# A change to a kernel

A Trainium2 kernel in raw Bass. Each change is traced through the code before it is run; then its result is given, and at the end why.

## The inputs

From the reference program:

~~~python
kernel_name = 'mk_xattn_seq_d4_seqx_r8_592f67'
~~~

The reference program's inputs, by name, type and shape:

~~~text
x: float32 [32, 64, 256]
ctx_2048: float32 [32, 64, 256]
mask_BxS2_ik0: int32 [32, 64]
mask_BxS2_bf1: bool [32, 64]
L0_xattn_ln1_scale: float32 [256]
L0_xattn_ln1_offset: float32 [256]
L0_xattn_wq1: float32 [256, 2048]
L0_xattn_bq1: float32 [2048]
L0_xattn_wk1: float32 [256, 2048]
L0_xattn_bk1: float32 [2048]
L0_xattn_wv1: float32 [256, 2048]
L0_xattn_bv1: float32 [2048]
L0_xattn_wo1: float32 [2048, 256]
L0_xattn_bo1: float32 [256]
L0_xattn_bias_k1: float32 [1, 1, 16, 128]
L0_xattn_bias_v1: float32 [1, 1, 16, 128]
L0_xattn_ln2_scale: float32 [256]
L0_xattn_ln2_offset: float32 [256]
L0_xattn_wq2: float32 [256, 2048]
L0_xattn_bq2: float32 [2048]
L0_xattn_wk2: float32 [256, 2048]
L0_xattn_bk2: float32 [2048]
L0_xattn_wv2: float32 [256, 2048]
L0_xattn_bv2: float32 [2048]
L0_xattn_wo2: float32 [2048, 256]
L0_xattn_bo2: float32 [256]
L0_xattn_bias_k2: float32 [1, 1, 16, 128]
L0_xattn_bias_v2: float32 [1, 1, 16, 128]
L0_xattn_ln_mlp_scale: float32 [256]
L0_xattn_ln_mlp_offset: float32 [256]
L0_xattn_w_fc1: float32 [256, 1024]
L0_xattn_b_fc1: float32 [1024]
L0_xattn_w_fc2: float32 [1024, 256]
L0_xattn_b_fc2: float32 [256]
L1_xattn_q_w: float32 [256, 256]
L1_xattn_q_b: float32 [256]
L1_xattn_kv_w: float32 [256, 512]
L1_xattn_kv_b: float32 [512]
L1_xattn_out_w: float32 [256, 256]
L1_xattn_out_b: float32 [256]
L1_xattn_postnorm_w: float32 [256]
L1_xattn_mlp_w1: float32 [256, 1024]
L1_xattn_mlp_b1: float32 [1024]
L1_xattn_mlp_w2: float32 [1024, 256]
L1_xattn_mlp_b2: float32 [256]
L2_xattn_ln1_w: float32 [256]
L2_xattn_ln1_b: float32 [256]
L2_xattn_q_w: float32 [256, 256]
L2_xattn_q_b: float32 [256]
L2_xattn_k_w: float32 [256, 256]
L2_xattn_k_b: float32 [256]
L2_xattn_v_w: float32 [256, 256]
L2_xattn_v_b: float32 [256]
L2_xattn_cproj_w: float32 [256, 256]
L2_xattn_cproj_b: float32 [256]
L2_xattn_ln2_w: float32 [256]
L2_xattn_ln2_b: float32 [256]
L2_xattn_fc_w: float32 [256, 1024]
L2_xattn_fc_b: float32 [1024]
L2_xattn_proj_w: float32 [1024, 256]
L2_xattn_proj_b: float32 [256]
L3_xattn_Wg: float32 [32, 64]
L3_xattn_bg: float32 [32]
L3_xattn_Wtheta: float32 [32, 64]
L3_xattn_btheta: float32 [32]
L3_xattn_Wphi: float32 [32, 64]
L3_xattn_bphi: float32 [32]
L3_xattn_Wz: float32 [64, 32]
L3_xattn_bz: float32 [64]
L3_xattn_gamma: float32 [64]
L3_xattn_beta: float32 [64]
~~~

## The kernel

This version passes the check below. Parts that the changes do not touch are left out, as marked.

~~~python
import math
from contextlib import ExitStack
import numpy as np
import concourse.bass as bass
from concourse import mybir
from concourse.alu_op_type import AluOpType as ALU
F32 = mybir.dt.float32
F32R = mybir.dt.float32r
I32 = mybir.dt.int32
U8 = mybir.dt.uint8
BF16 = mybir.dt.bfloat16
ACT = mybir.ActivationFunctionType
AX = mybir.AxisListType
P = 128
NB, SEQ, D = 32, 64, 256
TOK = NB * SEQ
TILES = TOK // P
KT = D // P
FF = 4 * D
FT = FF // P
CH = 512
NCH = TOK // CH
TPC = CH // P
BPC = CH // SEQ
# ... lines 25 to 27 left out
NHP = H0 // 2
STEPS = 2 * NHP * NCH
KEYS0 = SEQ + 1
CI = 32
PACK = 2048
PCOLS = PACK + 8
NPACK = 2 * NHP + 8
# ... lines 35 to 45 left out
ARENA = 12432
PJB = (0, 1, 2, 3)
ROWS = ("bo1", "bo2", "b_fc2", "out_b", "mlp_b2", "cproj_b", "proj_b", "bg")
class Steps:
    def __init__(self, sem, base):
        self.sem, self.base = sem, base
    def at(self, n):
        return n + (self.base + 1)
class Stage:
    def __init__(self, sem, ahead):
        self.sem, self.total, self.ahead = sem, ahead, ahead
# ... lines 57 to 60 left out
def build(nc, wpack, ctxT, ctx_tok, x_in, mask1, mask2, cols_in, rows_in, vb_in, out, spill):
    ctx = ExitStack()
    with ctx:
        def sb(name, cols, dt=F32):
            return ctx.enter_context(nc.sbuf_tensor(name, [P, cols], dt))
        def semaphore(name):
# ... lines 67 to 76 left out
        def cut(t, k):
            return t.rearrange("p (k n) -> p k n", k=k)
# ... lines 79 to 82 left out
        x_sb = cut(sb("x_sb", TILES * D)[:, :], TILES)
        ch = [sb(f"ch{i}", 2 * KT * TOK, F32R)[:, :] for i in range(2)]
        cT, hT = ([cut(t[:, s * KT * TOK:(s + 1) * KT * TOK], KT) for t in ch] for s in range(2))
        W = [[sb(f"W{b}{i}", PACK, F32R)[:, :] for i in range(2)] for b in range(2)]
        raw = sb("raw", PCOLS)
        hbias = [sb(f"hbias{b}", 8)[:, :] for b in range(2)]
        cols = sb("cols", NCOL)
        rows = cut(sb("rows", len(ROWS) * D)[:, :], len(ROWS))
# ... lines 91 to 95 left out
        ps = ctx.enter_context(nc.psum_tensor("ps", [P, 8, 512], F32))
# ... lines 97 to 106 left out
        def row(name):
            return rows[:, ROWS.index(name), :]
        ident = col("ident", 0, P)
        s_cols, s_rows, s_raw, s_vb, s_hb, s_mask, s_spill, s_back, s_out = (
            semaphore("s_" + s) for s in "cols rows raw vb hb mask spill back out".split())
# ... lines 112 to 114 left out
        def wait(e, sem, n):
            if n > 0:
                e.wait_ge(sem, n)
# ... lines 118 to 120 left out
        def split3(e, dst, lhs, rhs, start, stop):
            for n, (a, b) in enumerate(((0, 0), (0, 1), (1, 0))):
                last = e.matmul(dst, lhs[a], rhs[b], start=start and n == 0, stop=stop and n == 2,
                                skip_group_check=True)
            return last
        (w_used,) = (s.phase(NPACK) for s in stages("", 0, "w_used"))
        (w_lo,) = stages("pool", 2, "w_lo")
        (v_diff,) = stages("pool", 2, "v_diff")
        w_lo, v_diff = (s.phase(NPACK) for s in (w_lo, v_diff))
        NPAIR = 2 * NHP
        hb_ok = semaphore("hb_ok")
        F_PIECES = 4
        FIRST = (1, 2, 0, 3)
        (p_hi,) = (s.phase(NPACK) for s in stages("", 0, "p_hi"))
        f_hi, f_lo = (s.phase(NPACK * F_PIECES) for s in stages("", 0, "f_hi f_lo"))
        vraw = arena[:, ARENA - 4 * D:ARENA - 2 * D]
        vdiff = [arena[:, ARENA - (2 - b) * D:ARENA - (1 - b) * D] for b in range(2)]
        def two(t, h):
            return 2 * t + h + 1
        def pack_read(e, n):
            if n >= NPAIR:
                e.wait_ge(w_used.sem, w_used.at(n - NPAIR))
            elif n >= 0:
                e.wait_ge(a_wo, two(n * NCH + NCH - 1, 1))
        def pair_bias(e, n):
# ... lines 146 to 159 stand in the diff
        def quarter(k):
            return slice(k * PACK // F_PIECES, (k + 1) * PACK // F_PIECES)
        def first_act(e, i):
            a = quarter(FIRST[i])
            e.wait_ge(s_first[i], 16)
            e.activation(W[0][0][:, a], raw[:, a], ACT.Copy).then_inc(f_hi.sem, 1)
        def first_dve(e, i):
            a = quarter(FIRST[i])
            e.wait_ge(f_hi.sem, f_hi.at(i))
            e.tensor_tensor(W[0][1][:, a], raw[:, a], W[0][0][:, a].bitcast(F32), ALU.subtract).then_inc(f_lo.sem, 1)
            if i == F_PIECES - 1:
                e.wait_ge(f_lo.sem, f_lo.at(i))
                e.sem_inc(w_lo.sem, 1)
        def piece_act(e, n, nth, k):
            a = quarter(k)
            e.wait_ge(s_raw, n * 16)
            e.activation(W[n % 2][0][:, a], raw[:, a], ACT.Copy).then_inc(f_hi.sem, 1)
        def piece_dve(e, n, nth, k):
            a = quarter(k)
            e.wait_ge(f_hi.sem, f_hi.at(nth * F_PIECES + k))
            e.tensor_tensor(W[n % 2][1][:, a], raw[:, a], W[n % 2][0][:, a].bitcast(F32), ALU.subtract).then_inc(f_lo.sem, 1)
            if k == F_PIECES - 1:
                e.wait_ge(f_lo.sem, piece(nth, k))
                e.wait_ge(w_lo.sem, w_lo.at(n - 1))
                e.sem_inc(w_lo.sem, 1)
        def piece(nth, k):
            return f_lo.at(nth * F_PIECES + k)
        def sp_loads(e):
            x_tiles = x_in.rearrange("(t p) d -> p t d", p=P)
            ctx_cols = ctxT.rearrange("(k p) n -> p k n", p=P)
            def chunk_x(c):
                e.dma_start(x_sb[:, c * TPC:(c + 1) * TPC, :], x_tiles[:, c * TPC:(c + 1) * TPC, :]).then_inc(s_x[c], 16)
            def chunk_ctx(c):
                e.dma_start(ctxraw[:, :, c * CH:(c + 1) * CH], ctx_cols[:, :, c * CH:(c + 1) * CH]).then_inc(s_ctx[c], 16)
            def first(i):
                e.dma_start(raw[:, quarter(FIRST[i])], wpack[0, :, quarter(FIRST[i])]).then_inc(s_first[i], 16)
            chunk_x(0)
            e.dma_start(cols[:, :], cols_in[:, :]).then_inc(s_cols, 16)
            chunk_ctx(0)
            first(0)
            e.dma_start(raw[:, PACK:PCOLS], wpack[0, :, PACK:PCOLS]).then_inc(s_hb, 16)
            first(1)
            e.dma_start(vraw, vb_in[0, :].partition_broadcast(P)).then_inc(s_vb, 16)
            first(2)
# ... lines 204 to 215 stand in the diff
                e.dma_start(vraw, vb_in[bass.ds(n, 1), :].rearrange("a d -> (a d)").partition_broadcast(P)).then_inc(s_vb, 16)
            with e.Fori(NPAIR, NPACK) as n:
                e.wait_ge(w_lo.sem, w_lo.at(n - 1))
                e.dma_start(raw[:, :], wpack[bass.ds(n, 1), :, :].rearrange("a p n -> (a p) n")).then_inc(s_raw, 16)
        ATTEND = 2 * CH + 2 * BPC * KEYS0 + 2 * TPC * D + TPC * 2 * KEYS0 + 2 * TPC * P
        ctxraw = cut(arena[:, ATTEND:ATTEND + KT * TOK], KT)
        c_hi, c_lo = (s.phase(NCH * KT) for s in stages("", 0, "c_hi c_lo"))
        def context_act(e, c):
            a = slice(c * CH, (c + 1) * CH)
            e.wait_ge(s_ctx[c], 16)
            for k in range(KT):
                e.activation(cT[0][:, k, a], ctxraw[:, k, a], ACT.Copy).then_inc(c_hi.sem, 1)
        def context_dve(e, c):
            a = slice(c * CH, (c + 1) * CH)
            for k in range(KT):
                e.wait_ge(c_hi.sem, c_hi.at(c * KT + k))
                e.tensor_tensor(cT[1][:, k, a], ctxraw[:, k, a], cT[0][:, k, a].bitcast(F32), ALU.subtract).then_inc(c_lo.sem, 1)
# ... lines 233 to 241 left out
        vare, r0, ra, rb, rc, rstd, minus_half = (small[:, 40 + 4 * i:44 + 4 * i] for i in range(7))
        (s_small,) = (s.phase(1) for s in stages("", 0, "s_small"))
# ... lines 244 to 247 left out
        class Norm:
# ... lines 249 to 258 left out
            def split(self, e, c, l=0):
                e.wait_ge(self.s["lo"].sem, self.s["lo"].at(l * (NCH * KT) + c * KT + (KT - 1)))
# ... lines 261 to 283 left out
            def dve_x(self, e, c, l=0):
# ... lines 285 to 296 left out
                e.wait_ge(s["T"].sem, s["T"].at(g * KT - 1))
# ... lines 298 to 307 left out
            def dve_lo(self, e, c, l=0):
                for k in range(KT):
                    e.wait_ge(self.s["hi"].sem, self.s["hi"].at((l * NCH + c) * KT + k))
                    e.tensor_tensor(hT[1][:, k, bass.ds(c * CH, CH)], tn[:, k, :],
                                                      hT[0][:, k, bass.ds(c * CH, CH)].bitcast(F32), ALU.subtract).then_inc(self.s["lo"].sem, 1)
# ... lines 313 to 315 left out
            def pool_pow(self, e, c, l=0):
                g = l * NCH + c
                if self.kind != "none":
                    e.wait_ge(self.s["var"].sem, self.s["var"].at(g))
                    e.tensor_tensor(r0, vare, minus_half, ALU.pow).then_inc(self.s["pow"].sem, 1)
            def pool_row(self, e, c, row, l=0):
                g = l * NCH + c
                if row is not None:
                    e.wait_ge(self.s["x"].sem, self.s["x"].at(g))
                    settled(e)
                    xs = x_sb[:, bass.ds(c * TPC, TPC), :]
                    e.tensor_tensor(xs, xs, each(row, TPC), ALU.add).then_inc(self.x_plus.sem, 1)
            def pe(self, e, c, banks, l=0):
                g = l * NCH + c
                e.wait_ge(self.s["x"].sem, self.s["x"].at(g))
                e.wait_ge(self.s["ev"].sem, self.s["ev"].at(g * KT - 1))
                for k in range(KT):
                    for j in range(TPC):
                        ins = e.transpose(ps[:, banks[k], j * P:(j + 1) * P], xn[:, j, k * P:(k + 1) * P], ident)
                    ins.then_inc(self.s["T"].sem, 1)
# ... lines 336 to 339 left out
                ins.then_inc(self.s["T"].sem, 1)
# ... lines 341 to 343 left out
            def act_part(self, e, c, banks, part, l=0):
                s, g, k = self.s, l * NCH + c, part % KT
                if part < KT:
                    e.wait_ge(s["T"].sem, s["T"].at(g * KT + k))
                    e.wait_ge(s["lo"].sem, s["lo"].at(g * KT - 1))
                    settled(e)
                    e.activation(tn[:, k, :], ps[:, banks[k], :], ACT.Identity,
                                              bias=self.affine(l, KT + k), scale=self.affine(l, k)).then_inc(s["ev"].sem, 1)
                else:
                    e.wait_ge(s["ev"].sem, s["ev"].at(g * KT + k))
                    e.activation(hT[0][:, k, bass.ds(c * CH, CH)], tn[:, k, :], ACT.Copy).then_inc(s["hi"].sem, 1)
# ... lines 355 to 357 left out
        qs, ks, vs, sm, pts = got[0:2], *([cut(g, k) for g in got[a:b]] for a, b, k in ((2, 4, BPC), (4, 6, TPC), (6, 7, TPC), (7, 9, TPC)))
# ... lines 359 to 361 left out
        asum, arec = small[:, 96:96 + 2 * TPC], small[:, 112:112 + 2 * TPC]
        spare = small[:, 174:175]
        a_k, a_q, a_V, a_S, a_T, a_O, a_wo = (
            semaphore("a_" + s) for s in "keys queries values scores probsT heads out".split())
        a_ke, a_qe, a_exp, a_pt, a_oh = (
            semaphore("a_" + s) for s in "keys_copied queries_copied exp probs_copied heads_hi".split())
        a_kb, a_ve, a_mx, a_sub, a_sum, a_rec, a_nrm, a_ol, a_acc = (
            semaphore("a_" + s) for s in "bias_key values_copied max sub sum recip normed heads_lo added".split())
        pt_zero = semaphore("pt_zero")
        BS, BT, BO = (4, 5), 6, (7, 6)
        norm0 = Norm("layer", 1e-5, lambda l, j: col("ln1", l * 2 * KT + j), times=3)
        LAYER = NHP * NCH
        def key_slots(h):
            return slice(1 - h, 1 - h + SEQ)
# ... lines 376 to 385 stand in the diff
            else:
                e.wait_ge(w_lo.sem, w_lo.at(t // NCH))
# ... lines 388 to 404 stand in the diff
            e.wait_ge(a_kb, t // NCH + 1)
            for h in range(2):
                e.wait_ge(a_ke, two(t, h))
                e.wait_ge(a_qe, two(t, h))
                wait(e, a_sub, two(t - 1, h))
                for n in range(BPC):
                    r = n % 2 * SEQ
                    ins = e.matmul(ps[r:r + SEQ, BS[h], n // 2 * KEYS0:(n // 2 + 1) * KEYS0],
                                   qs[h][:, n * SEQ:(n + 1) * SEQ], ks[h][:, n, :], start=True, stop=True)
                ins.then_inc(a_S, 1)
        def pe_project(e, t, off, src, bank, h):
            c, w = t % NCH, W[t // NCH % 2]
            for k in range(KT):
                a = off + k * D + h * DH0
                ins = split3(e, ps[:, bank, :], [x[:, a:a + DH0] for x in w],
                             [x[:, k, c * CH:(c + 1) * CH] for x in src], k == 0, k == KT - 1)
            return ins
        def pe_values(e, t, j):
            c, w = t % NCH, W[t // NCH % 2]
            for i in range(2):
                a = (c * TPC + 2 * j + i) * P
                for k in range(KT):
                    ins = split3(e, ps[:, j, i * D:(i + 1) * D], [x[:, k, a:a + P] for x in cT],
                                 [x[:, (4 + k) * D:(5 + k) * D] for x in w], i == 0 and k == 0, k == KT - 1)
            ins.then_inc(a_V, 1)
        def pe_out(e, t, banks):
            w = W[t // NCH % 2]
            if t < NCH:
                pack_ready(e, t, 3)
            e.wait_ge(a_ol, two(t, 1))
            for j in range(2):
                for i in range(2):
                    a = (2 * j + i) * P
                    for h in range(2):
                        ins = split3(e, ps[:, banks[j], i * D:(i + 1) * D], [x[:, a:a + P] for x in oT[h]],
                                     [x[:, (6 + h) * D:(7 + h) * D] for x in w], i == 0 and h == 0, h == 1)
                ins.then_inc(a_wo, 1)
        def pe_transpose(e, t):
            e.wait_ge(a_nrm, t + 1)
            wait(e, a_ol, two(t - 1, 1))
            for n in range(TPC):
                ins = e.transpose(ps[:, BT, n * P:(n + 1) * P], sm[:, n, 1:1 + 2 * SEQ], ident)
            ins.then_inc(a_T, 1)
        def pe_heads(e, t):
            e.wait_ge(a_ve, two(t, 1))
            for h in range(2):
                e.wait_ge(a_pt, two(t, h if h == 0 else 1))
                wait(e, a_ol, two(t - 1, h))
                for n in range(TPC):
                    ins = e.matmul(ps[:, BO[h], n * P:(n + 1) * P], vs[t % 2][:, n, h * DH0:(h + 1) * DH0],
# ... lines 455 to 508 stand in the diff
            e.wait_ge(a_T, t + 1)
            src = cut(ps[:, BT, :], TPC)
            for h in range(2):
                wait(e, a_O, two(t - 1, h))
                own = src[h * SEQ:(h + 1) * SEQ]
                e.activation(pts[h][0:SEQ, :, 0:SEQ], own[:, :, 0:SEQ], ACT.Copy)
                e.activation(pts[h][SEQ:P, :, SEQ:P], own[:, :, SEQ:P], ACT.Copy).then_inc(a_pt, 1)
        def act_heads(e, t):
            wait(e, a_wo, two(t - 1, 1))
            for h in range(2):
# ... lines 519 to 530 stand in the diff
            for t in range(-1, STEPS):
                u = t + 1
                last = u == STEPS
                if t >= 0:
                    for h in range(2):
# ... lines 536 to 558 stand in the diff
                    act_probs(e, t)
                for h in range(2):
# ... lines 561 to 588 stand in the diff
            e.scalar_tensor_tensor(oT[h][1], ps[:, BO[h], :], head_col(t, 3, h), oT[h][0].bitcast(F32),
                                   ALU.add, ALU.subtract).then_inc(a_ol, 1)
        def dve_shift(e, t, h):
            cells = cut(ps[:, BS[h], 0:TPC * KEYS0], TPC)
            e.wait_ge(a_S, two(t, h))
            e.tensor_reduce(amax[h], cells, axis=AX.X, op=ALU.max).then_inc(a_mx, 1)
            e.wait_ge(a_mx, two(t, h))
            wait(e, a_T, t)
            e.tensor_tensor(sm[:, :, h * KEYS0:(h + 1) * KEYS0], cells, many(amax[h], KEYS0), ALU.subtract).then_inc(a_sub, 1)
        def dve_scale(e, t):
            e.wait_ge(a_exp, two(t, 1))
            e.tensor_reduce(asum, sm.rearrange("p n (h k) -> p (n h) k", h=2), axis=AX.X, op=ALU.add).then_inc(a_sum, 1)
# ... lines 601 to 606 left out
        def dve_add(e, t, banks):
            l, c = t // LAYER, t % NCH
            for j in range(2):
                e.wait_ge(a_wo, two(t, j))
                if t % LAYER < NCH:
                    e.wait_ge(norm0.x_plus.sem, norm0.x_plus.at(l * NCH + c))
                wait(e, a_acc, two(t - NCH, j))
                xs = x_sb[:, c * TPC + 2 * j:c * TPC + 2 * j + 2, :]
                e.tensor_tensor(xs, cut(ps[:, banks[j], :], 2), xs, ALU.add).then_inc(a_acc, 1)
        def dve_stats(e, l, c):
            if l == 0:
                e.wait_ge(s_x[c], 16)
            else:
                e.wait_ge(a_acc, two(l * LAYER - NCH + c, 1))
            norm0.dve_stats(e, c, l)
        def dve_attend(e):
            e.memset(minus_half, -0.5).then_inc(s_small.sem, 1)
# ... lines 624 to 632 stand in the diff
            for t in range(-1, STEPS):
                u = t + 1
                last = u == STEPS
                if t >= 1:
                    dve_heads(e, t - 1, 0)
                if t >= 0:
                    dve_shift(e, t, 0)
                if t >= 1:
                    dve_heads(e, t - 1, 1)
# ... lines 642 to 650 stand in the diff
                        at = 0 if h == 0 else SEQ
                        ins = e.tensor_copy(ks[h][:, :, at:at + 1], each(head_col(u, 2, h), BPC))
# ... lines 653 to 667 stand in the diff
                    wait(e, a_O, two(u - 2, 1))
# ... lines 669 to 678 stand in the diff
                    context_dve(e, t + 2)
# ... lines 680 to 686 stand in the diff
            return None
        def pool_attend(e):
            e.wait_ge(s_small.sem, s_small.at(0))
            norm0.pool_pow(e, 0)
            e.wait_ge(s_hb, 16)
            e.tensor_copy(hbias[0], raw[:, PACK:PCOLS]).then_inc(hb_ok, 1)
            pair_bias(e, 0)
# ... lines 694 to 719 stand in the diff
        M |= zip("gl res".split(), stages("dve", 2, "m_gl m_res"))
        gelu, resid = arena[:, 0:2 * CH], cut(arena[:, 2 * CH:2 * CH + TILES * D], TILES)
        gelu = cut(gelu, 2)
        gsp = [[split_arena[:, a * CH:(a + 1) * CH] for a in b] for b in ((0, 2), (3, 1))]
        (r_plus,) = stages("pool", 2, "r_plus")
        class Next:
            lead = after_act = asp_read = None
            def __init__(self):
                self.after = {}
        def mlp(which, func, norm, nxt, out_row, residual, seam, front):
            s = {k: v.phase(NCH * (1 if k == "res" else FT)) for k, v in M.items()}
            xr, x0 = (r_plus.phase(NCH), 0) if residual is not None else (norm.x_plus, 2 * NCH if which == 0 else 0)
            l = 2 if which == 0 else 0
            pack = (2 * NHP, 2 * NHP + 3, 2 * NHP + 6)[which]
            w1 = [w.rearrange("p (q k n) -> p q k n", k=KT, n=D) for w in W[pack % 2]]
# ... lines 735 to 753 stand in the diff
                    g = c * FT + f
# ... lines 755 to 760 stand in the diff
                        if part == "stats" and not first:
                            e.wait_ge(s["res"].sem, s["res"].at(m))
                        elif part == "stats" and which == 0:
                            e.wait_ge(a_acc, two(STEPS - NCH + m, 1))
# ... lines 765 to 775 stand in the diff
            def act(e, c, first, last):
                for f in range(FT):
                    g = c * FT + f
                    e.wait_ge(s["W1"].sem, s["W1"].at(g))
                    e.wait_ge(s["gl"].sem, s["gl"].at(g - 2))
                    e.activation(gelu[:, f % 2, :], ps[:, f % 2, :], func, bias=col(f"fb{which}", f)).then_inc(s["gel"].sem, 1)
                    e.wait_ge(s["gel"].sem, s["gel"].at(g))
                    e.wait_ge(s["W2"].sem, s["W2"].at(g - 2))
                    if first and f == 0 and front.asp_read is not None:
                        e.wait_ge(*front.asp_read)
                    e.activation(gsp[f % 2][0], gelu[:, f % 2, :], ACT.Copy).then_inc(s["gh"].sem, 1)
# ... lines 787 to 793 stand in the diff
            @by_chunks
            def pool(e, c, first, last):
                if first and which == 0:
                    for j in range(1, NCH):
                        norm.pool(e, j, row(out_row), l)
                if first and which:
                    norm.pool(e, NCH - 1, norm.row)
                if residual is not None:
                    if first:
                        e.wait_ge(s_back, 16)
                    rt = base[:, bass.ds(c * TPC, TPC), :]
                    settled(e)
                    e.tensor_tensor(rt, rt, each(row(out_row), TPC), ALU.add).then_inc(xr.sem, 1)
                if not first and nxt is not None:
                    nxt.pool(e, c - 1, nxt.row)
# ... lines 809 to 814 left out
            def start(e):
                norm.split(e, 0, l)
                e.wait_ge(w_lo.sem, w_lo.at(pack))
# ... lines 818 to 820 left out
            def pe(e, c, first, last):
                for f in range(FT):
                    if first and f == 0:
                        up(e, 0, 2)
                    elif first and f == 1:
                        pass
                    elif f + 1 < FT:
                        up(e, c, f + 1)
                    elif not last:
# ... lines 830 to 848 stand in the diff
                if last:
                    e.wait_ge(s["W2"].sem, s["W2"].at(NCH * FT - 1))
                    e.sem_inc(w_used.sem, 1)
            return s, start, Parts(pe, act, dve, pool)
        G = H1 // 2
        PW = 2 * DH1
        HT = CH // 2
        mask_ready = semaphore("mask_ready")
        class Slots:
            ON_ACT, ON_DVE = ("q", "kc", "kh", "v"), ("out", "row")
# ... lines 859 to 877 left out
        def narrow(layer, norm, nxt, qb, kb, vb, out_row, mask, before, then):
# ... lines 879 to 889 left out
            BT, BP, BJ = (4, 5), (6,) if own else (5, 6), (7, 5) if own else (7, 4)
            S_done, T_done, P_done, J_in, A_out, q_mask, V_out, kv_done = (
                semaphore(f"h{layer}_{n}") for n in "scores probsT values filled act_out qmask dve_out keysvalues".split())
            max_done, sub_done, exp_done, p_copied, inv_done, mul_done, hi_done, lo_done, x_bias, sel_done, b_split, v_zero = (
                semaphore(f"h{layer}_{n}") for n in "max sub exp copied inv mul hi lo xbias sel bsplit vzero".split())
# ... lines 895 to 907 left out
            sel32, sel, spare = small[:, 168:172], small[:, 172:174].bitcast(BF16), small[:, 174:175]
# ... lines 909 to 951 left out
                    return use[1].s["ev"].sem, use[1].s["ev"].at(use[2] * KT + use[3])
# ... lines 953 to 1030 left out
            def pe_transpose(e, u):
                e.wait_ge(exp_done, u + 1)
                if u:
                    e.wait_ge(p_copied, u)
                for half in range(2):
                    use = slots.newest.get((u, BT[half])) or (slots.newest.get((-1, BT[half])) if u == 0 else None)
                    if use is not None:
                        e.wait_ge(*out_of(use))
                    if BT[half] == BP[0] and u:
                        e.wait_ge(mul_done, u)
                    for n in range(4):
                        ins = e.transpose(ps[:, BT[half], n * P:(n + 1) * P], t[u % 2][:, 4 * half + n, :], ident)
                ins.then_inc(T_done, 1)
            def pe_values(e, u):
# ... lines 1045 to 1063 left out
                e.wait_ge(norm.s["ev"].sem, norm.s["ev"].at((NCH - 1) * KT - 1))
# ... lines 1065 to 1150 left out
            def act_hi(e, w):
                p, part = (w // 2, slice(w % 2 * SEQ, (w % 2 + 1) * SEQ)) if own else (w, slice(0, P))
# ... lines 1153 to 1175 left out
            def dve_lo(e, w):
                p, part = (w // 2, slice(w % 2 * SEQ, (w % 2 + 1) * SEQ)) if own else (w, slice(0, P))
                e.wait_ge(hi_done, w + 1)
                e.tensor_tensor(asp[p % 2][1][:, :, part], cut(o[:, 0:KT * UB * SEQ], KT),
                                asp[p % 2][0][:, :, part].bitcast(F32), ALU.subtract).then_inc(lo_done, 1)
            def dve(e):
# ... lines 1182 to 1194 left out
                for u in range(NU + 1):
# ... lines 1196 to 1232 left out
                    step, first = (8, 9) if own else (4, 5)
# ... lines 1234 to 1297 left out
        next0, next1, next2 = Next(), Next(), Next()
# ... lines 1299 to 1309 left out
        next0.lead = mlp0_start
        next0.after = {0: Parts(pe_last_values, act_last_probs, nothing, None), 1: Parts(nothing, act_last_split, dve_last_split, None),
                       2: Parts(pe_last_out, nothing, dve_last_out, None), 3: Parts(nothing, act_piece(2), dve_piece(2), None),
                       4: Parts(nothing, act_piece(3), dve_piece(3), None)}
        next1.lead, next1.after_act = mlp1_start, fetch_residual
        next2.lead, next2.after_act = mlp2_start, nothing
        F_done, pj_done, zT_done, Y_done, wy_done, z_exp, fT_ok, yT_ok, z_max, z_neg, tp_ok, z_rec, gx_ok, wy_ok, z_st, z_nrm = (
            semaphore(f"z_{n}") for n in
# ... lines 1318 to 1334 left out
            e.wait_ge(mlp2["res"].sem, mlp2["res"].at(0))
# ... lines 1336 to 1341 left out
            e.wait_ge(mlp2["res"].sem, mlp2["res"].at(NCH - 1))
# ... lines 1343 to 1389 left out
        def act_tiles(e):
            for t in range(TILES + 2):
# ... lines 1392 to 1396 left out
                if t < TILES:
# ... lines 1398 to 1401 left out
                    for q in range(4):
                        ins = e.activation(ff[b][:, q, :], ps[:, 2 + q // 2, q % 2 * D:(q % 2 + 1) * D], ACT.Exp,
                                           bias=zneg[b][:, q:q + 1], accum_out=zsum[b][:, q:q + 1])
# ... lines 1405 to 1538 left out
def kernel(**inputs):
# ... lines 1540 to 1549 left out
    for a in (1, 2):
        g = {n: v[f"{f0}{n}{a}"] for n in ("wq", "wk", "wv", "wo", "bq", "bk", "bv", "bias_k", "bias_v")}
        for w in range(NHP):
            c = slice(w * 2 * DH0, (w + 1) * 2 * DH0)
            bias = [g[n].reshape(-1)[c].reshape(2, DH0).T for n in ("bq", "bk", "bias_k", "bias_v")]
# ... lines 1555 to 1564 left out
    wpack = np.stack([np.concatenate(p, axis=1) for p in packs])
# ... lines 1566 to 1604 left out
    rows = np.concatenate([v[f0 + "bo1"], v[f0 + "bo2"], v[f0 + "b_fc2"], v[f1 + "out_b"], v[f1 + "mlp_b2"],
# ... lines 1606 to 1620 left out
~~~

## The check

Each version is built for the chip and then run in the instruction-level simulator with its race detector on. The run must end, and the outputs must be finite and agree with the reference within bounds. A version can fail by a data race, a semaphore race, a deadlock, NaN or inf, wrong values, a read of memory that it has not written, or a refusal by the build. The simulator fills memory that was never written with NaN and refuses most reads of bytes that still belong to an earlier tile.

## Change 1, to the kernel above

~~~diff
--- before.py
+++ after.py
@@ -146,14 +146,16 @@
             e.wait_ge(s_vb, n * 16 + 16)
             pack_read(e, n - 2)
             e.tensor_tensor(vdiff[n % 2], vraw[:, 0:D], vraw[:, D:2 * D], ALU.subtract).then_inc(v_diff.sem, 1)
+        def pair_columns(e, n):
+            pair_bias(e, n)
+            e.wait_ge(s_raw, n * 16)
+            e.tensor_copy(hbias[n % 2], raw[:, PACK:PCOLS]).then_inc(hb_ok, 1)
         def split_pool(e, n, nth):
             b = n % 2
             if n < NPAIR:
-                pair_bias(e, n)
+                pair_columns(e, n)
             e.wait_ge(s_raw, n * 16)
             pack_read(e, n - 2)
-            if n < NPAIR:
-                e.tensor_copy(hbias[b], raw[:, PACK:PCOLS])
             e.tensor_copy(W[b][0], raw[:, 0:PACK]).then_inc(p_hi.sem, 1)
             e.wait_ge(p_hi.sem, p_hi.at(nth))
             e.tensor_tensor(W[b][1], raw[:, 0:PACK], W[b][0].bitcast(F32), ALU.subtract).then_inc(w_lo.sem, 1)
@@ -204,12 +206,17 @@
             chunk_x(1)
             chunk_ctx(1)
             first(3)
-            e.dma_start(rows.rearrange("p r d -> p (r d)"), rows_in[:].partition_broadcast(P)).then_inc(s_rows, 16)
             for c in (2, 3):
                 chunk_x(c)
                 chunk_ctx(c)
-            e.wait_ge(hb_ok, 1)
-            with e.Fori(1, NPAIR) as n:
+            e.dma_start(rows.rearrange("p r d -> p (r d)"), rows_in[:].partition_broadcast(P)).then_inc(s_rows, 16)
+            for n in range(1, 3):
+                e.wait_ge(hb_ok, n)
+                e.wait_ge(w_lo.sem, w_lo.at(n - 1))
+                e.dma_start(raw[:, :], wpack[n, :, :]).then_inc(s_raw, 16)
+                e.wait_ge(v_diff.sem, v_diff.at(n - 1))
+                e.dma_start(vraw, vb_in[n, :].partition_broadcast(P)).then_inc(s_vb, 16)
+            with e.Fori(3, NPAIR) as n:
                 e.wait_ge(w_lo.sem, w_lo.at(n - 1))
                 e.dma_start(raw[:, :], wpack[bass.ds(n, 1), :, :].rearrange("a p n -> (a p) n")).then_inc(s_raw, 16)
                 e.wait_ge(v_diff.sem, v_diff.at(n - 1))
@@ -376,10 +383,7 @@
         def head_col(t, what, h):
             return hbias[t // NCH % 2][:, 2 * what + h:2 * what + h + 1]
         def bias_ready(e, t):
-            if t // NCH == 0:
-                e.wait_ge(hb_ok, 1)
-            else:
-                e.wait_ge(w_lo.sem, w_lo.at(t // NCH))
+            e.wait_ge(hb_ok, t // NCH + 1)
         def pack_ready(e, t, k):
             if t // NCH == 0:
                 e.wait_ge(f_lo.sem, f_lo.at(k))
@@ -388,17 +392,16 @@
         def norm_turn(t, first, later):
             for l in range(3):
                 c = t - LAYER * l + (later if l else first)
-                if 0 <= c < NCH and (l or c) and not (l == 2 and c > 1):
+                if 0 <= c < NCH and (l or c) and not (l == 2 and c):
                     return l, c
             return None
         def pe_norm(e, t, first):
-            n = norm_turn(t, 2, 2)
+            n = norm_turn(t, 1, 2)
             if n is not None and (n[0] == 0) == first:
-                if t >= 0:
-                    e.wait_ge(a_sub, two(t, 1))
+                e.wait_ge(a_sub, two(t, 1))
                 norm0.pe(e, n[1], BS, n[0])
         def pe_scores(e, t):
-            n = norm_turn(t - 1, 2, 2)
+            n = norm_turn(t - 1, 1, 2)
             if t == 0 or n is not None:
                 l, c = n or (0, 0)
                 e.wait_ge(norm0.s["ev"].sem, norm0.s["ev"].at((l * NCH + c) * KT + KT - 1))
@@ -455,54 +458,58 @@
                                    pts[h][:, n, :], start=True, stop=True)
                 ins.then_inc(a_O, 1)
         def pe_attend(e):
-            e.wait_ge(s_cols, 16)
-            norm0.pe(e, 0, BS)
+            e.wait_ge(pt_zero, 1)
+            for n in range(WARM):
+                e.matmul(ps[:, 7, 0:P], pts[0][:, 0, :], pts[0][:, 0, :], start=True, stop=True)
             for t in range(-1, STEPS):
                 u = t + 1
                 last = u == STEPS
                 if t >= 0:
                     pe_scores(e, t)
-                if not last:
-                    if u % NCH == 0:
-                        pack_ready(e, u, 0)
-                    if u < NCH:
-                        e.wait_ge(c_lo.sem, c_lo.at(u * KT + KT - 1))
-                    for h in range(2):
-                        wait(e, a_ve, two(t, h))
-                        pe_project(e, u, 2 * D, cT, h, h).then_inc(a_k, 1)
+                if last:
+                    e.wait_ge(a_ve, two(t, 1))
+                    next0.lead(e)
+                    pe_transpose(e, t)
+                    pe_out(e, t - 1, (2, 3))
+                    continue
+                if u % NCH == 0:
+                    pack_ready(e, u, 0)
+                if u < NCH:
+                    e.wait_ge(c_lo.sem, c_lo.at(u * KT + KT - 1))
+                for h in range(2):
+                    wait(e, a_ve, two(t, h))
+                    pe_project(e, u, 2 * D, cT, h, h).then_inc(a_k, 1)
+                if t < 0:
+                    e.wait_ge(s_cols, 16)
+                    norm0.pe(e, 0, BS)
+                pe_norm(e, t, True)
                 if t >= 1:
                     pe_out(e, t - 1, (2, 3))
                 pe_norm(e, t, False)
-                if last:
-                    e.wait_ge(a_ve, two(t, 1))
-                    next0.lead(e)
-                    e.wait_ge(a_acc, two(t - 1, 1))
                 for j in range(2):
-                    if not last:
-                        if u == 0:
-                            pack_ready(e, u, 1)
-                        e.wait_ge(a_ke, two(u, j))
-                        pe_values(e, u, j)
+                    if u == 0:
+                        pack_ready(e, u, 1)
+                    e.wait_ge(a_ke, two(u, j))
+                    pe_values(e, u, j)
                     if t >= 0 and j == 0:
                         pe_transpose(e, t)
-                if not last:
-                    if u == 0:
-                        pack_ready(e, u, 2)
-                    if u % LAYER < NCH:
-                        norm0.split(e, u % NCH, u // LAYER)
-                    for h in range(2):
-                        wait(e, a_acc, two(t - 1, h))
-                        pe_project(e, u, 0, hT, 2 + h, h).then_inc(a_q, 1)
-                pe_norm(e, t, True)
-                if t >= 0 and not last:
+                if u == 0:
+                    pack_ready(e, u, 2)
+                if u % LAYER < NCH:
+                    norm0.split(e, u % NCH, u // LAYER)
+                for h in range(2):
+                    wait(e, a_acc, two(t - 1, h))
+                    pe_project(e, u, 0, hT, 2 + h, h).then_inc(a_q, 1)
+                if t >= 0:
                     pe_heads(e, t)
         def pe_last_values(e):
             pe_heads(e, STEPS - 1)
         def pe_last_out(e):
             pe_out(e, STEPS - 1, BS)
-        def act_norm(e, t, first, parts):
-            n = norm_turn(t, 2, 2)
-            if n is not None and (n[0] == 0) == first:
+        WARM = 16
+        def act_norm(e, t, parts):
+            n = norm_turn(t, 1, 2)
+            if n is not None:
                 for part in parts:
                     norm0.act_part(e, n[1], BS, part, n[0])
         def act_probs(e, t):
@@ -519,12 +526,14 @@
                 e.wait_ge(a_O, two(t, h))
                 e.activation(oT[h][0], ps[:, BO[h], :], ACT.Identity, bias=head_col(t, 3, h)).then_inc(a_oh, 1)
         def act_attend(e):
-            e.wait_ge(s_cols, 16)
+            e.wait_ge(s_small.sem, s_small.at(0))
+            e.activation(spare, minus_half[:, 0:1], ACT.Copy)
             context_act(e, 0)
             first_act(e, 0)
+            e.wait_ge(s_cols, 16)
+            first_act(e, 1)
             norm0.act_part(e, 0, BS, 0)
             norm0.act_part(e, 0, BS, 1)
-            first_act(e, 1)
             norm0.act_part(e, 0, BS, 2)
             norm0.act_part(e, 0, BS, 3)
             first_act(e, 2)
@@ -536,23 +545,23 @@
                         cells = sm[:, :, h * KEYS0:(h + 1) * KEYS0]
                         e.wait_ge(a_sub, two(t, h))
                         e.activation(cells, cells, ACT.Exp, scale=1.0 / math.sqrt(DH0)).then_inc(a_exp, 1)
-                if not last:
-                    if u % NCH == 0:
-                        bias_ready(e, u)
-                    for h in range(2):
-                        wait(e, a_S, two(t, h))
-                        e.wait_ge(a_k, two(u, h))
-                        e.activation(ks[h][:, :, key_slots(h)], cut(ps[:, h, :], BPC), ACT.Identity,
-                                     bias=head_col(u, 1, h)).then_inc(a_ke, 1)
-                if t < 0:
-                    context_act(e, 1)
-                act_norm(e, t, False, range(KT))
                 if last:
                     e.activation(spare, col("one"), ACT.Gelu)
                     e.wait_ge(a_q, two(t, 1))
-                    piece_act(e, NPAIR + 1, 1, 0)
-                    act_norm(e, t, False, range(KT, 2 * KT))
+                    piece_act(e, NPAIR + 1, 2, 0)
                     continue
+                if u % NCH == 0:
+                    bias_ready(e, u)
+                for h in range(2):
+                    wait(e, a_S, two(t, h))
+                    e.wait_ge(a_k, two(u, h))
+                    e.activation(ks[h][:, :, key_slots(h)], cut(ps[:, h, :], BPC), ACT.Identity,
+                                 bias=head_col(u, 1, h)).then_inc(a_ke, 1)
+                if t < 0:
+                    context_act(e, 1)
+                act_norm(e, t, range(KT))
+                if t in (0, 1, 2):
+                    act_norm(e, t, range(KT, 2 * KT))
                 if t == 0:
                     e.wait_ge(pt_zero, 1)
                 if t >= 0:
@@ -561,28 +570,30 @@
                     wait(e, a_S, two(t, h))
                     e.wait_ge(a_q, two(u, h))
                     e.activation(qs[h], ps[:, 2 + h, :], ACT.Identity, bias=head_col(u, 0, h)).then_inc(a_qe, 1)
-                act_norm(e, t, False, range(KT, 2 * KT))
-                act_norm(e, t, True, range(KT))
+                if t >= NCH:
+                    act_norm(e, t, range(KT, 2 * KT))
                 if t < 0:
                     first_act(e, 3)
                 if t >= 0:
                     act_heads(e, t)
-                act_norm(e, t, True, range(KT, 2 * KT))
                 if t in (0, 1):
                     context_act(e, t + 2)
+                if t == 1:
+                    for k in range(F_PIECES):
+                        piece_act(e, 1, 1, k)
         def act_last_probs(e):
             act_probs(e, STEPS - 1)
         def act_last_split(e):
             act_heads(e, STEPS - 1)
-            piece_act(e, NPAIR + 1, 1, 1)
+            piece_act(e, NPAIR + 1, 2, 1)
         def act_piece(k):
             def run(e):
                 if k == F_PIECES - 1:
                     pack_read(e, NPAIR - 1)
-                piece_act(e, NPAIR + 1, 1, k)
+                piece_act(e, NPAIR + 1, 2, k)
             return run
         def dve_piece(k):
-            return lambda e: piece_dve(e, NPAIR + 1, 1, k)
+            return lambda e: piece_dve(e, NPAIR + 1, 2, k)
         def dve_heads(e, t, h):
             e.wait_ge(a_oh, two(t, h))
             wait(e, a_wo, two(t - 1, 1))
@@ -624,9 +635,9 @@
             e.memset(pts[0], 0.0)
             e.memset(pts[1], 0.0).then_inc(pt_zero, 1)
             dve_stats(e, 0, 0)
-            norm0.dve_x(e, 0)
             context_dve(e, 0)
             first_dve(e, 0)
+            norm0.dve_x(e, 0)
             first_dve(e, 1)
             norm0.dve_lo(e, 0)
             first_dve(e, 2)
@@ -642,9 +653,11 @@
                 if t >= 0:
                     dve_shift(e, t, 1)
                     dve_scale(e, t)
-                if t in (0, 1, 2):
-                    norm0.dve_lo(e, t + 1)
-                if u % NCH == 0 and not last:
+                if last:
+                    piece_dve(e, NPAIR + 1, 2, 0)
+                    dve_add(e, t - 1, (2, 3))
+                    continue
+                if u % NCH == 0:
                     bias_ready(e, u)
                     wait(e, a_S, two(t, 1))
                     for h in range(2):
@@ -653,15 +666,17 @@
                     ins.then_inc(a_kb, 1)
                 if t >= 1:
                     dve_add(e, t - 1, (2, 3))
+                lo = norm_turn(t, 1, 2)
+                if t in (0, 1, 2):
+                    norm0.dve_lo(e, lo[1], lo[0])
+                if t == 0:
+                    first_dve(e, 3)
+                if t == 2:
+                    for k in range(F_PIECES):
+                        piece_dve(e, 1, 1, k)
                 turn = norm_turn(t, 2, 3)
                 if turn is not None:
                     dve_stats(e, *turn)
-                if t < 0:
-                    norm0.dve_x(e, 1)
-                    context_dve(e, 1)
-                if last:
-                    piece_dve(e, NPAIR + 1, 1, 0)
-                    continue
                 e.wait_ge(v_diff.sem, v_diff.at(u // NCH))
                 for j in range(2):
                     e.wait_ge(a_V, two(u, j))
@@ -669,10 +684,9 @@
                     e.tensor_tensor(vs[u % 2][:, 2 * j:2 * j + 2, :], cut(ps[:, j, :], 2),
                                     each(vdiff[u // NCH % 2], 2), ALU.add).then_inc(a_ve, 1)
                 if t < 0:
-                    first_dve(e, 3)
-                elif turn is not None:
+                    context_dve(e, 1)
+                if turn is not None:
                     norm0.dve_x(e, turn[1], turn[0])
-                lo = norm_turn(t, 2, 2)
                 if lo is not None and lo[0]:
                     norm0.dve_lo(e, lo[1], lo[0])
                 if t in (0, 1):
@@ -680,7 +694,7 @@
         def dve_last_split(e):
             for h in range(2):
                 dve_heads(e, STEPS - 1, h)
-            piece_dve(e, NPAIR + 1, 1, 1)
+            piece_dve(e, NPAIR + 1, 2, 1)
         def dve_last_out(e):
             dve_add(e, STEPS - 1, BS)
         def nothing(e, t=None):
@@ -694,26 +708,28 @@
             norm0.pool_pow(e, 1)
             norm0.pool_pow(e, 2)
             e.wait_ge(s_rows, 16)
+            e.wait_ge(norm0.s["x"].sem, norm0.s["x"].at(2))
             norm0.pool_row(e, 0, row("bo1"))
+            norm0.pool_pow(e, 3)
+            e.wait_ge(norm0.s["x"].sem, norm0.s["x"].at(3))
             norm0.pool_row(e, 1, row("bo1"))
-            norm0.pool_pow(e, 3)
-            norm0.pool_row(e, 2, row("bo1"))
-            norm0.pool_row(e, 3, row("bo1"))
-            for n in range(1, NHP + 1):
-                split_pool(e, n, n - 1)
+            pair_columns(e, 1)
+            for c in (2, 3):
+                e.wait_ge(a_nrm, c + 1)
+                norm0.pool_row(e, c, row("bo1"))
+            for n in range(2, NHP + 1):
+                split_pool(e, n, n - 2)
             for c in range(NCH):
                 norm0.pool(e, c, row("bo2"), 1)
             for n in range(NHP + 1, 2 * NHP + 1):
-                split_pool(e, n, n - 1)
+                split_pool(e, n, n - 2)
             norm0.pool(e, 0, row("b_fc2"), 2)
-        FAST = iter(range(2, NPACK))
-        POOLED = iter(range(NPAIR, NPACK))
+        FAST = iter(range(3, NPACK))
+        POOLED = iter(range(NPAIR - 1, NPACK))
         def by_chunks(chunk):
             def run(e):
-                chunk(e, 0, True, False)
-                with e.Fori(1, NCH - 1) as c:
-                    chunk(e, c, False, False)
-                chunk(e, NCH - 1, False, True)
+                for c in range(NCH):
+                    chunk(e, c, c == 0, c == NCH - 1)
             return run
         M = dict(zip("W1 W2".split(), stages("pe", 2, "m_W1 m_W2")))
         M |= zip("gel gh".split(), stages("act", 2, "m_gel m_gh"))
@@ -735,19 +751,29 @@
             w2 = [cut(w, FT) for w in W[(pack + 1) % 2]]
             base = x_sb if residual is None else residual
             nth = None if seam is None else next(FAST)
-            banks = (6, 7)
+            norm_banks = ((6, 7), (6, 7), (4, 5), (4, 5))
+            acc_banks = (2, 4, 6, 2)
             def norm_work(engine, f, c, first):
-                if first and which == 0:
-                    table = {"dve": {2: [("lo", 1), ("stats", 2)], 3: [("x", 2)], 4: [("stats", 3)], 5: [("x", 3)],
-                                     6: [("lo", 2)], 7: [("lo", 3)]},
-                             "pe": {4: [("T", 2)], 6: [("T", 3)]},
-                             "act": {5: [(0, 2), (1, 2)], 6: [(2, 2), (3, 2)], 7: [(k, 3) for k in range(2 * KT)]}}
-                    return [(norm, part, m, l) for part, m in table[engine].get(f, ())]
+                if which == 0 and FT * c + f < FT + 4:
+                    table = {"dve": {0: [("stats", 1)], 1: [("x", 1)], 2: [("stats", 2)], 4: [("x", 2)],
+                                     5: [("lo", 1), ("stats", 3)], 6: [("x", 3)], 7: [("lo", 2)], FT + 3: [("lo", 3)]},
+                             "pe": {3: [("T", 1)], 5: [("T", 2)], FT: [("T", 3)]},
+                             "act": {4: [(0, 1), (1, 1)], 5: [(2, 1), (3, 1)], 6: [(0, 2), (1, 2)], 7: [(2, 2), (3, 2)],
+                                     FT + 1: [(0, 3), (1, 3)], FT + 2: [(2, 3), (3, 3)]}}
+                    if first or FT * c + f in table[engine]:
+                        return [(norm, part, m, l) for part, m in table[engine].get(FT * c + f, ())]
                 n, m = (norm, NCH - 1) if first else (nxt, c - 1)
                 if n is None:
                     return []
                 table = {"dve": {1: "stats", 2: "x", FT - 1: "lo"}, "pe": {3: "T"}, "act": {4 + i: i for i in range(2 * KT)}}
                 return [(n, table[engine][f], m, 0)] if f in table[engine] else []
+            def result(e, c):
+                e.wait_ge(s["W2"].sem, s["W2"].at(c * FT + (FT - 1)))
+                e.wait_ge(xr.sem, xr.at(c + x0))
+                tiles = slice(c * TPC, (c + 1) * TPC)
+                b = acc_banks[c]
+                e.tensor_tensor(x_sb[:, tiles, :], ps[:, b:b + 2, :].rearrange("p b (t d) -> p (b t) d", d=D),
+                                base[:, tiles, :], ALU.add).then_inc(s["res"].sem, 1)
             @by_chunks
             def dve(e, c, first, last):
                 for f in range(FT):
@@ -755,6 +781,8 @@
                     e.wait_ge(s["gh"].sem, s["gh"].at(g))
                     e.wait_ge(s["W2"].sem, s["W2"].at(g - 2))
                     e.tensor_tensor(gsp[f % 2][1], gelu[:, f % 2, :], gsp[f % 2][0].bitcast(F32), ALU.subtract).then_inc(s["gl"].sem, 1)
+                    if f == 0 and not first:
+                        result(e, c - 1)
                     if first and f in front.after:
                         front.after[f].dve(e)
                     for n, part, m, turn in norm_work("dve", f, c, first):
@@ -765,11 +793,8 @@
                         {"stats": n.dve_stats, "x": n.dve_x, "lo": n.dve_lo}[part](e, m, turn)
                     if last and seam is not None and f in (2, 4, 6):
                         piece_dve(e, seam, nth, f // 2 - 1)
-                e.wait_ge(s["W2"].sem, s["W2"].at(c * FT + (FT - 1)))
-                e.wait_ge(xr.sem, xr.at(c + x0))
-                rt = base[:, bass.ds(c * TPC, TPC), :]
-                e.tensor_tensor(x_sb[:, bass.ds(c * TPC, TPC), :],
-                                              ps[:, 2:4, :].rearrange("p b (t d) -> p (b t) d", d=D), rt, ALU.add).then_inc(s["res"].sem, 1)
+                if last:
+                    result(e, c)
                 if last and seam is not None:
                     piece_dve(e, seam, nth, F_PIECES - 1)
             @by_chunks
@@ -787,7 +812,7 @@
                     if first and f in front.after:
                         front.after[f].act(e)
                     for n, part, m, turn in norm_work("act", f, c, first):
-                        n.act_part(e, m, banks, part, turn)
+                        n.act_part(e, m, norm_banks[c], part, turn)
                     if last and seam is not None and f % 2:
                         e.wait_ge(s["W1"].sem, s["W1"].at((NCH - 1) * FT + f))
                         piece_act(e, seam, nth, f // 2)
@@ -830,19 +855,22 @@
                         norm.split(e, c + 1, l)
                         up(e, c + 1, 0)
                     if first and f % 2 == 0:
-                        e.wait_ge(f_lo.sem, piece(2 * which + 1, f // 2))
+                        e.wait_ge(f_lo.sem, piece(2 * which + 2, f // 2))
                     e.wait_ge(s["gl"].sem, s["gl"].at(c * FT + f))
-                    if f == 0:
-                        e.wait_ge(s["res"].sem, s["res"].at(c - 1))
+                    if f == 0 and c == NCH - 1:
+                        e.wait_ge(s["res"].sem, s["res"].at(0))
+                    if f == 0 and c == 2 and (which == 0 or nxt is not None):
+                        n = nxt if nxt is not None else norm
+                        e.wait_ge(n.s["ev"].sem, n.s["ev"].at(KT - 1))
                     for j in range(TPC):
-                        ins = split3(e, ps[:, 2 + j // 2, j % 2 * D:(j % 2 + 1) * D],
+                        ins = split3(e, ps[:, acc_banks[c] + j // 2, j % 2 * D:(j % 2 + 1) * D],
                                      [g[:, j * P:(j + 1) * P] for g in gsp[f % 2]],
                                      [w[:, f, :] for w in w2], f == 0 and j % 2 == 0, f == FT - 1)
                     ins.then_inc(s["W2"].sem, 1)
                     if first and f in front.after:
                         front.after[f].pe(e)
                     for n, _, m, turn in norm_work("pe", f, c, first):
-                        n.pe(e, m, banks, turn)
+                        n.pe(e, m, norm_banks[c], turn)
                     if last and f == FT - 2:
                         e.wait_ge(s["W1"].sem, s["W1"].at(NCH * FT - 1))
                         e.sem_inc(w_used.sem, 1)
~~~

### Trace

1. Hunks in order.
   - Pool gets `pair_columns`, so every pair's `hbias` copy increments `hb_ok`.
   - SP moves the `rows` load later, peels loads n=1,2 with `hb_ok` waits, and starts its loop at 3.
   - `bias_ready` waits on `hb_ok`. `norm_turn` ends at l=2, c=0, and PE/ACT turns use `first`=1.
   - PE's attention loop is reordered, with 16 warm matmuls into bank 7, and loses its `a_acc` wait before the MLP.
   - ACT and DVE are reordered. Pack 1 is split on ACT/DVE (`piece_act(e, 1, 1, k)`), and piece numbers rise by one.
   - Pool rows 2,3 wait for `a_nrm`. `by_chunks` is unrolled.
   - The MLP gets `acc_banks` (2,4,6,2) and `norm_banks`. Its result add moves into the next chunk, and norm chunks 1 to 3 go through a new table.

2. Does `hbias` stay safe? Pair 2 overwrites `hbias[0]`; `pair_columns` first runs `pair_bias`, whose `pack_read(e, 0)` waits for `a_wo` >= two(3,1) = 8. That output step waits for `a_ol`, so the last head-bias reads are done. `bias_ready` for u=4 waits for `hb_ok` >= 2, which is exactly Pool's copy for n=1.

3. Can `raw` be overwritten early? Load 1 waits for `hb_ok` 1 and `w_lo.at(0)`. Load 2 waits for `hb_ok` 2 and `w_lo.at(1)`, and the latter is given by `piece_dve(e,1,1,3)` after `f_lo` piece 3 and `w_lo.at(0)`. In the loop from load 3, Pool's `w_lo` increment follows its `hbias` copy. Pool's n=2 increment needs `s_raw` 32, hence `w_lo.at(1)`, so the two incrementing engines are ordered.

4. Numbering. Pieces: first pack 0, pack 1 takes 1, NPAIR+1 takes 2, `FAST` starts at 3, and readers use `2 * which + 2`. Pool's `split_pool` now uses n-2, so n=NPAIR takes NPAIR-2 and `POOLED` starts at NPAIR-1. The counts agree.

5. Start, t=-1. PE waits for `pt_zero`, so the warm matmuls read zeroed `pts[0]`; bank 7 is next written by `pe_heads` on the same engine, and ACT writes `pts` only after `a_T`. `WARM` is bound before the call. The key projection needs `f_lo.at(0)` and `c_lo.at(1)`; DVE makes both before `dve_x(0)`. ACT makes context 0 and pieces 0 and 1 before waiting for the transposes. No cycle. ACT's `spare` read of `minus_half` waits for `s_small`.

6. Trips t=0 to 3.
   - t=0: PE transposes chunk 1 into banks 4,5 after `a_sub` two(0,1) = 2; x(1) came from DVE at t=-1. ACT evacuates and makes hi, and DVE makes lo, which PE needs for u=1. `first_dve(3)` serves `pe_out(0)` at t=1.
   - t=1: `dve_add(0)` needs `x_plus.at(0)`; Pool waits for x(2), made at DVE's t=0.
   - t=2: `dve_add(1)` needs Pool past `pow(3)` and x(3), both from DVE's t=1. `piece_dve` for pack 1 waits for ACT's t=1 pieces, whose load needs `w_lo.at(0)` from t=0.
   - t=3: `dve_add(2)` needs Pool past `pair_columns(1)` and `a_nrm` >= 3. The printed Pool code shows no probability normalisation, and the DVE scale helper precedes the add, though its last lines are left out. No cycle appears.

7. Later turns. With l=1, DVE stats of chunk 0 fall at t=LAYER-3, after `dve_add(LAYER-4)` in that same trip; PE transposes one trip later, and u=LAYER projects queries at t=LAYER-1, after lo. With l=2 only c=0 remains; PE's turn is t=STEPS-2, and `pe_scores` at STEPS-1 finds it and waits for `ev`. Chunk 1 moves to the MLP table.

8. Is the deleted `a_acc` wait missed? `pe_out(STEPS-2)` writes banks 2,3 and MLP chunk 0 accumulates there. PE's first accumulation waits for `gl` 0, which DVE issues after `dve_add(STEPS-2)`. The Trainium skill calls the VectorE queue strict FIFO, so that wait covers the read.

9. MLP banks.
   - Chunk 0 uses 2,3; chunk 1 uses 4,5, whose `pe_last_out` data DVE read at f=2, before later `gl`.
   - Chunk 2 uses 6,7 after `n.s["ev"].at(KT - 1)`, which covers the next norm's chunk 0.
   - Chunk 3 reuses 2,3 after `res.at(0)`, issued by DVE at c=1, f=0.
   - At c=2, norm transposes enter 4,5 at f=3, after `gl` 19; `result(1)` stands before `gl` 17 on DVE. Result 2 precedes `gl` 25, which PE passes before leaving the MLP, so following code finds 6,7 read.
   - Norm evacuations at c=3, f=4,5 precede ACT's `gh` 30, hence `gl` 31, so 4,5 are clear too.

10. First-MLP table. Heads in 7,6 are read before `pe_last_out` passes `a_ol`; T(1) at f=3 is later. x(2) at DVE f=4 follows T(1) at PE f=3; T(2) at f=5 needs ev(1) from ACT f=4; lo(1) at DVE f=5 frees `tn` for ACT f=6. T(3) at c=1, f=0 needs x(3) from f=6. The next up projections need lo(1) by c=0, f=7, lo(2) by c=1, f=7, lo(3) by c=2, f=7; all come earlier. The stats key only appears at c=0, so its `res` branch is not taken wrongly.

11. Could the next norm overwrite `tn` while lo(3) reads it? lo(3) is at DVE c=1, f=3, after `gl` 11; ACT at f=4 starts nxt chunk 0, whose T follows only `gl` 11. The line that can close it is `e.wait_ge(s["lo"].sem, s["lo"].at(g * KT - 1))`: at(-1) equals the phase base, the total of earlier phases if the norms share stages. Norm's constructor is left out; the unconditional wait at g=0 and the shared `M` phases point that way. The `xn` overwrite at f=2 is closed separately by `gh` 10, which needs W1 10, issued after T(3).

12. Unrolled chunks make `acc_banks[c]` a plain index. `result` waits for W2 of the whole chunk and for `xr`; nxt stats at f=1 wait for `res`, issued at f=0.

13. The riskiest access is ACT's `tn` write at c=1, f=4, closed by the `lo` phase-base wait under the shared-phase reading. So the forecast is a pass, with that left-out constructor as the main doubt.

Verdict before the run: it passes the check (chance of passing: 75 in 100).

### Result

The version passed the check. It also gave the right result on a Trainium2 chip.

## Why change 1 passed

A near version failed with a data race:

~~~text
RaceCondition: Single-core race (core 0)
WRITE(raw) without proper synchronization with prior op READ(raw) which is Pool instruction #15, but this WRITE is only synchronized with Pool instructions through #13. The current op is SDMA packets on HWDGE queue of SP (qSPDynamicHW) engines 0,1,2,3,4,5,6,7,8,9,10,11,12,13,14,15 (#18 on engine 0).
Prior Instruction I-8480 :  PL TensorCopy wait:S[s_raw]>=16 out=[dt.float32@hbias1_set:[[8, 128], [1, 8]]] in=[dt.float32@raw_set+2048:[[2056, 128], [1, 8]]]  update:S[hb_ok]++1
[cut]
~~~

From that version to this one:

~~~diff
--- before.py
+++ after.py
@@ -211,6 +211,11 @@
                 chunk_ctx(c)
             e.dma_start(rows.rearrange("p r d -> p (r d)"), rows_in[:].partition_broadcast(P)).then_inc(s_rows, 16)
-            e.wait_ge(hb_ok, 1)
-            with e.Fori(1, NPAIR) as n:
+            for n in range(1, 3):
+                e.wait_ge(hb_ok, n)
+                e.wait_ge(w_lo.sem, w_lo.at(n - 1))
+                e.dma_start(raw[:, :], wpack[n, :, :]).then_inc(s_raw, 16)
+                e.wait_ge(v_diff.sem, v_diff.at(n - 1))
+                e.dma_start(vraw, vb_in[n, :].partition_broadcast(P)).then_inc(s_vb, 16)
+            with e.Fori(3, NPAIR) as n:
                 e.wait_ge(w_lo.sem, w_lo.at(n - 1))
                 e.dma_start(raw[:, :], wpack[bass.ds(n, 1), :, :].rearrange("a p n -> (a p) n")).then_inc(s_raw, 16)
@@ -750,5 +755,5 @@
             acc_banks = (2, 4, 6, 2)
             def norm_work(engine, f, c, first):
-                if which == 0 and FT * c + f < FT + 4 and (first or engine != "dve" or f != 1):
+                if which == 0 and FT * c + f < FT + 4:
                     table = {"dve": {0: [("stats", 1)], 1: [("x", 1)], 2: [("stats", 2)], 4: [("x", 2)],
                                      5: [("lo", 1), ("stats", 3)], 6: [("x", 3)], 7: [("lo", 2)], FT + 3: [("lo", 3)]},
~~~

The place easiest to break is reuse of `raw` after pack 1. Pack 1 is now split by ACT and DVE: `piece_act(e, 1, 1, k)` and `piece_dve(e, 1, 1, k)`. So `w_lo.at(1)` comes from DVE's `e.sem_inc(w_lo.sem, 1)`. Pool still reads `raw[:, PACK:PCOLS]` in `pair_columns(e, 1)`, and nothing on that DVE path waits for it.

The near version waited once, `e.wait_ge(hb_ok, 1)`, then loaded n=1 onwards behind `w_lo` alone. Load 2 could therefore replace `raw` while Pool copied pair 1's bias columns. The message names that read: the TensorCopy into `hbias1_set`, `wait:S[s_raw]>=16`, updating `hb_ok`. The write, SP's DMA, was ordered with Pool only through #13. That this write is load 2 is likely: the message does not print n.

Here n=1 and n=2 are peeled, and `e.wait_ge(hb_ok, n)` makes load 2 wait for `hb_ok` 2, the increment carried by that very copy. In the loop from n=3, `e.Fori(3, NPAIR)`, the wait `w_lo.at(n - 1)` is met by Pool's own subtraction, placed after its bias copy.

The deciding rule, from code and message: with no barrier in between, the waits before a load protect a buffer from other engines' compute reads only if their increments together follow every such read. The `norm_work` edit is inert: `FT + 1` is not among the DVE keys, so both conditions reach the same fallback.

The trace in hindsight. Step 3 decided it: it gave `hb_ok` 2 as load 2's added wait and Pool's own increment in the loop from load 3, though it did not spell out that `w_lo.at(1)` alone leaves Pool's read open. Step 2 named the copy that raises `hb_ok` to 2.



Step 11 rested on Norm's left-out constructor for the `tn` reuse; the clean run settles that doubt for the simulator, and the right chip result agrees. Step 6 left open the omitted end of DVE's scale helper; the pass shows no deadlock there.

To carry over. When the work behind a shared semaphore count moves to another engine, list every reader of the buffer that the count releases, and check that any reader left on the old engine is still covered by a wait, an explicit drain or a barrier before the next load.
